# A change to a kernel

A Trainium2 kernel in raw Bass. Each change is traced through the code before it is run; then its result is given, and at the end why.

## The inputs

From the reference program:

~~~python
kernel_name = 'mk_xattn_ffn_d2_seqx_r4_6aefb0'
~~~

The reference program's inputs, by name, type and shape:

~~~text
x: float32 [8, 112, 256]
ctx_1024: float32 [8, 375, 256]
mask_SxS2_fk0: float32 [112, 375]
L0_xattn_w_q: float32 [256, 256]
L0_xattn_b_q: float32 [256]
L0_xattn_w_kv: float32 [256, 512]
L0_xattn_b_kv: float32 [512]
L0_xattn_w_out: float32 [256, 256]
L0_xattn_b_out: float32 [256]
L0_ffn_centroids: float32 [8, 256]
L0_ffn_Wp: float32 [256, 256]
L0_ffn_bp: float32 [256]
L0_ffn_W1: float32 [8, 256, 1024]
L0_ffn_b1: float32 [8, 1024]
L0_ffn_W2: float32 [8, 1024, 256]
L0_ffn_b2: float32 [8, 256]
L1_xattn_Wq: float32 [256, 256]
L1_xattn_Wkv: float32 [512, 256]
L1_xattn_Wout: float32 [256, 256]
L1_ffn_w1: float32 [1024, 256]
L1_ffn_conv_w: float32 [1024, 1, 3]
L1_ffn_conv_b: float32 [1024]
L1_ffn_w2: float32 [256, 1024]
~~~

## The kernel

This version passes the check below. Parts that the changes do not touch are left out, as marked.

~~~python
import concourse.bass as bass
from concourse import mybir
from contextlib import ExitStack
F32 = mybir.dt.float32
F32R = mybir.dt.float32r
BF16 = mybir.dt.bfloat16
I32 = mybir.dt.int32
U32 = mybir.dt.uint32
ALU = mybir.AluOpType
ACT = mybir.ActivationFunctionType
AX = mybir.AxisListType
B, S, D = 8, 112, 256
# ... lines 13 to 16 left out
T = B * S
DC = D // 128
HALF = T // 2
E, F = 8, 1024
FC = F // 128
LN_EPS = 1e-5
NR = 2.0 ** 23 * 1.5
GROUPS = 4
NT = (2 * T + E * 127) // 128
def product3(nc, out, w, x, first=True, last=True):
    ins = None
    for k, ((wh, wl), (xh, xl)) in enumerate(zip(w, x)):
        for n, (a, b) in enumerate(((wh, xh), (wh, xl), (wl, xh))):
            ins = nc.tensor.matmul(out, a, b, start=first and k == 0 and n == 0,
                                   stop=last and k == len(w) - 1 and n == 2)
    return ins
def xattn_ffn_kernel(nc, x, ctx, mask, w_q0, b_q0, w_kv0, b_kv0, w_out0, b_out0, centroids, w_p, b_p,
# ... lines 34 to 38 left out
    def pb(name, shape=(128, 512), dt=F32):
        return scope[-1].enter_context(nc.psum_tensor(name, list(shape), dt))
    phase_sems = []
    def sem(name):
        phase_sems.append(nc.alloc_semaphore(name))
        return phase_sems[-1]
# ... lines 45 to 52 left out
    with main:
        x_sb = sb("x_sb", [S, B, D])
        ident = sb("ident", [128, 128])
        ones = sb("ones", [128, 128])
        xn = sb("xn", [S, B, D])
        wu_t = sb("wu_t", [128, DC, F], F32R)
        wd_t = sb("wd_t", [128, FC, D], BF16)
# ... lines 60 to 66 left out
        with setup:
            id_zero = sem("id_zero")
            id_done = sem("id_done")
            with nc.Block() as block:
                @block.gpsimd
                def _(pool):
                    nc.gpsimd.memset(ident[:], 0.0).then_inc(id_zero, 1)
                    nc.gpsimd.memset(ones[:], 1.0).then_inc(id_zero, 1)
# ... lines 75 to 78 left out
        def chain(name):
            s = sem(name)
            n = [0]
            def bind(eng):
                def link(ins):
                    n[0] += 1
                    ins.then_inc(s, 1)
                    eng.wait_ge(s, n[0])
                return link
            return bind
        def attention_layer(tag, scale, sources, transposed, x_from, bias_q, bias_kv, bias_out, mask):
            st = ExitStack()
            scope.append(st)
            with st:
# ... lines 93 to 120 left out
                xnt = sb(f"{tag}_xnt", [128, 2, DC, HALF], F32R)
                qp = sb(f"{tag}_qp", [128, 2, DC, HALF], F32R)
# ... lines 123 to 131 left out
                s = pb(f"{tag}_s", (128, 2048))
                ring = [pb(f"{tag}_ring{i}") for i in range(4)]
# ... lines 134 to 200 left out
                def columns(b):
                    return slice(b * S, (b + 1) * S)
# ... lines 203 to 206 left out
                with nc.Block() as block:
                    @block.sync
                    def _(sp):
# ... lines 210 to 220 left out
                        def load_x(half):
                            bs = slice(4 * half, 4 * half + 4)
                            sp.dma_start(x_sb[:, bs], x_from.rearrange("b s d -> s b d")[:, bs]).then_inc(x_in[half], 16)
# ... lines 224 to 254 left out
                    def _(pool):
# ... lines 256 to 280 left out
                        def biased(b):
                            wait_read(pool, "bo")
                            pool.wait_ge(xn_out, 4 if b < 4 else 8)
                            g_.tensor_tensor(x_sb[:, b], x_sb[:, b], bo_all[:], ALU.add).then_inc(x_biased, 1)
# ... lines 285 to 326 left out
                    def _(act):
# ... lines 328 to 367 left out
                        def normal(half, c):
# ... lines 369 to 371 left out
                            a.activation(xnt[:, 0, c], bank("xt", half, c)[:, 0:HALF], ACT.Copy).then_inc(xt_hi, 1)
                        def queries(half, m):
                            wait_filled(act, "q", half, m)
                            src = bank("q", half, m)[:, 0:HALF]
# ... lines 376 to 382 left out
                        def odd_heads(half, m):
                            act.wait_ge(side_out, 1)
                            cols = slice(half * HALF, (half + 1) * HALF)
# ... lines 386 to 418 left out
                        a.activation(tick[:, 2:3], ones[0:1, 0:1], ACT.Exp)
# ... lines 420 to 478 left out
                    def _(dve):
                        v = nc.vector
                        def moments(half):
# ... lines 482 to 484 left out
                            for b in bs:
                                v.bn_stats(stats[:, b], x_sb[:, b]).then_inc(stats_out, 1)
# ... lines 487 to 489 left out
                        def normal(half):
                            dve.wait_ge(rstd_out, half + 1)
                            for b in range(4 * half, 4 * half + 4):
                                v.tensor_scalar(xn[:, b], x_sb[:, b], mv[:, b, 0:1], rstd[:, b:b + 1], ALU.subtract,
                                                ALU.mult).then_inc(xn_out, 1)
                        def weight(n, which):
# ... lines 496 to 499 left out
                            if which < 2:
                                for e in range(2):
                                    ins = v.tensor_tensor(by_row_group(lo, e), head_sorted(src, e),
                                                          by_row_group(hi, e).bitcast(F32), ALU.subtract)
                            else:
                                ins = v.tensor_tensor(lo, src, hi.bitcast(F32), ALU.subtract)
                            ins.then_inc(is_read("wt", which) if transposed else w_lo, 1)
# ... lines 507 to 510 left out
                        def first_keys(m):
                            dve.wait_ge(k_first, m + 1)
                            src, hi, lo = bank("k", 0, m)[:, 0:SKP], kp[:, 0, 0, m].bitcast(F32), kp[:, 0, 1, m]
                            if mask is None:
                                ins = v.scalar_tensor_tensor(lo, src, b_col[:, DC + m:DC + m + 1], hi, ALU.add, ALU.subtract)
                            else:
                                ins = v.tensor_tensor(lo, src, hi, ALU.subtract)
                            ins.then_inc(is_read("k", 0, m), 1)
                        def turned_x(half, c):
                            dve.wait_ge(xt_hi, DC * half + c + 1)
                            v.tensor_tensor(xnt[:, 1, c], bank("xt", half, c)[:, 0:HALF], xnt[:, 0, c].bitcast(F32),
                                            ALU.subtract).then_inc(is_read("xt", half, c), 1)
                        def queries(half, m):
                            dve.wait_ge(q_hi, DC * half + m + 1)
                            src, hi, lo = bank("q", half, m)[:, 0:HALF], qp[:, 0, m].bitcast(F32), qp[:, 1, m]
                            if mask is None:
                                ins = v.scalar_tensor_tensor(lo, src, b_col[:, m:m + 1], hi, ALU.add, ALU.subtract)
                            else:
                                ins = v.tensor_tensor(lo, src, hi, ALU.subtract)
                            ins.then_inc(is_read("q", half, m), 1)
                        def even_heads(half, m):
                            cols = slice(half * HALF, (half + 1) * HALF)
# ... lines 533 to 537 left out
                        def maxima(t, i):
                            dve.wait_ge(s_filled, t + 1)
                            pair = slice(2 * i, 2 * i + 2)
                            if mask is None:
                                v.reduce_max(mx[:, t % 2, pair], s[0:S].rearrange("p (r n) -> p r n", r=4)[:, pair, 0:SK],
                                             AX.X).then_inc(max_raw, 1)
                            else:
                                if t >= 2:
                                    wait_filled(dve, "et", t - 2, 2)
                                for r in (2 * i, 2 * i + 1):
                                    v.memset(tick[:, r % 2:r % 2 + 1], 0.0)
                                    ins = v.tensor_tensor_reduce(
                                        out=es[:, t % 2, r, 0:SK], in0=s[0:S, r * 512:r * 512 + SK], in1=mask_sb[:], scale=1.0,
                                        scalar=-3.0e38, op0=ALU.add, op1=ALU.max, accum_out=mx[:, t % 2, r:r + 1])
                                ins.then_inc(max_raw, 1)
                            dve.wait_ge(max_raw, 2 * t + i + 1)
                            v.tensor_scalar(shift[:, t % 2, pair], mx[:, t % 2, pair], -scale, None, ALU.mult)\
# ... lines 555 to 569 left out
                        def add(b):
                            wait_filled(dve, "y", b)
                            if mask is None:
                                dve.wait_ge(x_biased, b + 1)
                            v.tensor_tensor(x_sb[:, b, :], x_sb[:, b, :], bank("y", b)[0:S, 0:D], ALU.add)\
                                .then_inc(is_read("y", b), 1)
# ... lines 576 to 641 left out
                    def _(pe):
# ... lines 643 to 657 left out
                        def biases():
                            pe.wait_ge(row_out, 2)
                            wait_free(pe, "bias")
                            for i in range(2 * DC):
                                nc.tensor.matmul(bank("bias")[:, 2 * i:2 * i + 2], b_turned[0:1, i * 128:(i + 1) * 128],
                                                 ones[0:1, 0:2], start=True, stop=True)
                            for c in range(DC):
                                last = nc.tensor.matmul(bank("bias")[:, 64 + c * S:64 + (c + 1) * S],
                                                        b_row[0:1, 2 * D + c * 128:2 * D + (c + 1) * 128], ones[0:1, 0:S],
# ... lines 667 to 708 left out
                        def turned_x(half, c):
                            pe.wait_ge(xn_out, 4 * half + 4)
                            wait_free(pe, "xt", half, c)
                            for i in range(4):
                                last = nc.tensor.transpose(bank("xt", half, c)[:, i * S:(i + 1) * S],
                                                           xn[:, 4 * half + i, c * 128:(c + 1) * 128], ident[0:S, 0:S])
                            last.then_inc(is_filled("xt", half, c), 1)
                        def queries(half, m):
# ... lines 717 to 720 left out
                            product(bank("q", half, m)[:, 0:HALF], [(wr[:, 0, 0, k, ms], wr[:, 1, 0, k, ms]) for k in range(DC)],
                                    [(xnt[:, 0, k], xnt[:, 1, k]) for k in range(DC)]).then_inc(is_filled("q", half, m), 1)
                        def scores(t):
# ... lines 724 to 733 left out
                            for n, (i, j) in enumerate(((0, 0), (0, 1), (1, 0))):
                                for r in range(4):
                                    rows = slice(32 * r, 32 * r + 32)
                                    last = nc.tensor.matmul(s[0:S, r * 512:r * 512 + SKP], qz[rows, e, i, c, columns(b)],
# ... lines 738 to 844 left out
        def experts_phase():
            st = ExitStack()
            scope.append(st)
            with st:
# ... lines 849 to 925 left out
                hb = [pb(f"ex_h{i}", (128, 1024)) for i in range(2)]
                yb = [pb(f"ex_y{i}") for i in range(2)]
                tb = [pb(f"ex_t{i}") for i in range(2)]
# ... lines 929 to 987 left out
                with nc.Block() as block:
# ... lines 989 to 1079 left out
                    def _(act):
                        a = nc.scalar
                        a.activation(cen_sq, cen[:], ACT.Square, accum_out=cen_s[:, 0:1]).then_inc(cen_ss, 1)
                        a.activation(tick[:], ones[0:1, 0:1], ACT.Gelu)
# ... lines 1084 to 1108 left out
                        for half in range(2):
# ... lines 1110 to 1114 left out
                            act.dma_start(xn_rows.rearrange("(b s) d -> s b d", s=S)[:, bs], xn[:, bs]).then_inc(xn_kept, 16)
# ... lines 1116 to 1133 left out
                        for n in range(4):
                            act.wait_ge(wt_ps, n + 1)
                            dst = wu_t[:, n] if n < 2 else wd_t[:, 4 * (n - 2):4 * (n - 1)].rearrange("p c d -> p (c d)")
                            a.activation(dst, hb[n % 2][:], ACT.Copy).then_inc(wt_out, 1)
                    @block.vector
                    def _(dve):
                        link = link_dve(dve)
                        v = nc.vector
                        for b in range(B + 2):
                            if b < B:
                                v.bn_stats(stats[:, b], x_sb[:, b]).then_inc(stats_out, 1)
# ... lines 1145 to 1147 left out
                            if b >= 2:
                                dve.wait_ge(rstd_out, b - 1)
                                v.tensor_scalar(xn[:, b - 2], x_sb[:, b - 2], mv[:, b - 2, 0:1], rstd[:, b - 2:b - 1],
# ... lines 1151 to 1194 left out
                        link(v.tensor_scalar(n_tiles[:], n_tiles[:], NR, NR, ALU.add, ALU.subtract))
# ... lines 1196 to 1209 left out
                        link(v.tensor_scalar(tile_f[:], tile_f[:], NR, NR, ALU.add, ALU.subtract))
# ... lines 1211 to 1270 left out
                        for n, w in enumerate((wu, wd)):
                            flat = w[:].rearrange("p a b -> p (a b)")
                            link(v.tensor_scalar(flat, flat, wrec[:, n:n + 1], NR, ALU.mult, ALU.add))
                            link(v.tensor_scalar(flat, flat, NR, -1.0, ALU.subtract, ALU.max))
                            v.tensor_scalar(flat, flat, 1.0, None, ALU.min).then_inc(wq_out, 1)
                        for b in range(B):
                            dve.wait_ge(back_in[b], 32)
                            for j in range(2):
                                if j:
                                    dve.wait_ge(added, 2 * b + 1)
                                v.scalar_tensor_tensor(x_sb[:, b], back[:, j, b], share[:, j, b:b + 1], x_sb[:, b],
                                                       ALU.mult, ALU.add).then_inc(added, 1)
                    @block.tensor
                    def _(pe):
# ... lines 1285 to 1293 left out
                        def turned_x(b):
# ... lines 1295 to 1297 left out
                            for c in range(DC):
                                last = nc.tensor.transpose(wide4[b % 4][:, c * S:(c + 1) * S], xn[:, b, c * 128:(c + 1) * 128],
# ... lines 1300 to 1325 left out
                        for m in range(DC):
                            last = nc.tensor.matmul(tb[1][0:S, 32:32 + E], ones[:, 0:S], cen_t2[:, m], start=m == 0, stop=m == 1)
# ... lines 1328 to 1349 left out
                        def turn(i):
                            pe.wait_ge(xg_in[i % 3], 16 * (i // 3 + 1))
                            if i >= 2:
                                pe.wait_ge(xg_out, i - 1)
                            for c in range(DC):
                                last = nc.tensor.transpose(tb[i % 2][:, c * 128:(c + 1) * 128],
                                                           xg[:, i % 3, c * 128:(c + 1) * 128], ident[:])
                            last.then_inc(xg_ps, 1)
                        def up(i):
                            pe.wait_ge(xg_out, i + 1)
                            pe.wait_ge(w1_in[i % 3], 16 * (i // 3 + 1))
                            if i >= 2:
                                pe.wait_ge(h_out, 2 * i - 2)
                            for f in range(FC):
                                for k in range(DC):
                                    last = nc.tensor.matmul(hb[i % 2][:, f * 128:(f + 1) * 128],
                                                            w1_s[:, i % 3, k, f * 128:(f + 1) * 128],
                                                            xg_t[:, i % 2, k * 128:(k + 1) * 128], start=k == 0, stop=k == 1)
                                if f % 4 == 3:
                                    last.then_inc(h_ps, 1)
                        def down(i):
                            pe.wait_ge(h_out, 2 * i + 2)
                            pe.wait_ge(w2_out, i + 1)
                            if i >= 2:
                                pe.wait_ge(e_out, i - 1)
                            for f in range(FC):
                                last = nc.tensor.matmul(yb[i % 2][:, 0:D], h_t[:, i % 2, f], w2_s[:, i % 2, f * D:(f + 1) * D],
                                                        start=f == 0, stop=f == FC - 1)
                            last.then_inc(e_ps, 1)
                        pe.wait_ge(source_out, 1)
                        turn(0)
                        turn(1)
                        up(0)
                        for i in range(NT):
                            if i + 2 < NT:
                                turn(i + 2)
                            if i + 1 < NT:
                                up(i + 1)
                            down(i)
                        pe.wait_ge(ws_out, 2)
                        pe.wait_ge(xg_out, NT)
                        nc.tensor.matmul(tb[0][:, 0:2], ones[:], wsum[:], start=True, stop=True).then_inc(ws_ps, 1)
                        pe.wait_ge(h_out, 2 * NT)
                        for n in range(4):
                            pe.wait_ge(wq_out, n // 2 + 1)
                            if n >= 2:
                                pe.wait_ge(wt_out, n - 1)
                            for i in range(8):
                                if n < 2:
                                    src = wu[:, i, n * 128:(n + 1) * 128]
                                else:
                                    c = 4 * (n - 2) + i // 2
                                    src = wd[:, i % 2, c * 128:(c + 1) * 128]
                                last = nc.tensor.transpose(hb[n % 2][:, i * 128:(i + 1) * 128], src, ident[:])
                            last.then_inc(wt_ps, 1)
            end_phase()
        def bit_ffn_phase():
            st = ExitStack()
            scope.append(st)
            with st:
                HB = B // 2
                cw = sb("cw", [128, FC, 3])
                cb = sb("cb", [128, FC])
                stats = sb("bf_stats", [S, B, 6])
                mv = sb("bf_mv", [S, B, 2])
                std = sb("bf_std", [S, B])
                rstd = sb("bf_rstd", [S, B])
                shift_x = sb("bf_shift_x", [S, B])
                am = sb("bf_am", [S, 2, B])
                rs = sb("bf_rs", [S, 2, B])
                dq = sb("bf_dq", [S, 2, B])
                xr = sb("bf_xr", [S, B, D])
                xh_t = sb("bf_xh_t", [128, 2, DC, T], F32R)
                conv = sb("bf_conv", [128, 2, HB, S])
                hs = sb("bf_hs", [128, FC, T])
                hr = sb("bf_hr", [128, 2, HALF])
                hq = sb("bf_hq", [128, FC, T], BF16)
                peak = sb("bf_peak", [S, B, FC])
                diag = sb("bf_diag", [S, B, S])
                tick = sb("bf_tick", [1, 1])
# ... lines 1430 to 1442 stand in the diff
                t_lo = sem("bf_t_lo")
                u_ps = sem("bf_u_ps")
                c_mid = sem("bf_c_mid")
                c_left = sem("bf_c_left")
                c_right = sem("bf_c_right")
                s_out = sem("bf_s_out")
                m_out = sem("bf_m_out")
                a_ps = sem("bf_a_ps")
                a_out = sem("bf_a_out")
                dg = sem("bf_dg")
                r_ps = sem("bf_r_ps")
                hr_out = sem("bf_hr_out")
                hq_out = sem("bf_hq_out")
                d_ps = sem("bf_d_ps")
                d_out = sem("bf_d_out")
                stored = sem("bf_stored")
                link_dve = chain("bf_dve_chain")
                def batches(half):
                    return range(HB * half, HB * half + HB)
                def columns(half):
                    return slice(half * HALF, (half + 1) * HALF)
                with nc.Block() as block:
                    @block.sync
                    def _(sp):
                        sp.dma_start(cw[:], conv_w.rearrange("(c p) o k -> p c (o k)", p=128)).then_inc(c_in, 16)
                        sp.dma_start(cb[:], conv_b.rearrange("(c p) -> p c", p=128),
                                     allow_slow_non_contiguous=True).then_inc(c_in, 16)
                        for half in range(2):
                            sp.wait_ge(d_out, HB * half + HB)
                            bs = slice(HB * half, HB * half + HB)
                            sp.dma_start(out.rearrange("b s d -> s b d")[:, bs], x_sb[:, bs]).then_inc(stored, 16)
                        sp.wait_ge(stored, 32)
                    @block.scalar
                    def _(act):
                        a = nc.scalar
                        act.wait_ge(var_out, 1)
                        a.activation(std[:], mv[:, :, 1], ACT.Sqrt).then_inc(std_out, 1)
                        a.activation(tick[:], ones[0:1, 0:1], ACT.Silu)
                        act.wait_ge(shift_out, 2)
                        for b in range(B):
                            a.activation(xn[:, b], x_sb[:, b], ACT.Identity, bias=shift_x[:, b:b + 1],
                                         scale=rstd[:, b:b + 1]).then_inc(xn_out, 1)
                        act.wait_ge(c_in, 32)
                        def upper(half):
                            act.wait_ge(t_ps, half + 1)
                            a.activation(xh_t[:, 0, :, columns(half)],
                                         pt[:].rearrange("p (c n) -> p c n", c=2)[:, :, 0:HALF], ACT.Copy).then_inc(t_hi, 1)
                        def middle(half, j):
                            n = FC * half + j
                            act.wait_ge(u_ps, n + 1)
                            if n >= 2:
                                act.wait_ge(s_out, n - 1)
                            a.activation(conv[:, n % 2].rearrange("p b s -> p (b s)"), pu[n % 3][:, 0:HALF], ACT.Identity,
                                         bias=cb[:, j:j + 1], scale=cw[:, j, 1:2]).then_inc(c_mid, 1)
                        def silu(half, j):
                            n = FC * half + j
                            act.wait_ge(c_right, n + 1)
                            a.activation(hs[:, j, columns(half)], conv[:, n % 2].rearrange("p b s -> p (b s)"),
                                         ACT.Silu).then_inc(s_out, 1)
                        def diagonal(half):
                            act.wait_ge(a_out, half + 1)
                            for b in batches(half):
                                last = a.activation(diag[:, b], ident[0:S, 0:S], ACT.Identity, scale=rs[:, 1, b:b + 1])
                            last.then_inc(dg, 1)
                        for half in range(2):
                            upper(half)
                            middle(half, 0)
                            for j in range(FC):
                                if j + 1 < FC:
                                    middle(half, j + 1)
                                silu(half, j)
                                if half and j == 3:
                                    diagonal(0)
                        diagonal(1)
                    @block.vector
                    def _(dve):
                        link = link_dve(dve)
                        v = nc.vector
                        for b in range(B):
                            v.bn_stats(stats[:, b], x_sb[:, b]).then_inc(stats_out, 1)
                        for b in range(B):
                            dve.wait_ge(stats_out, b + 1)
                            v.bn_aggr(mv[:, b], stats[:, b]).then_inc(stats_out, 1)
                        dve.wait_ge(stats_out, 2 * B)
                        v.tensor_scalar(mv[:, :, 1], mv[:, :, 1], LN_EPS, None, ALU.add).then_inc(var_out, 1)
                        dve.wait_ge(std_out, 1)
                        v.reciprocal(rstd[:], std[:]).then_inc(shift_out, 1)
                        dve.wait_ge(shift_out, 1)
                        v.scalar_tensor_tensor(shift_x[:], mv[:, :, 0], -1.0, rstd[:], ALU.mult, ALU.mult).then_inc(shift_out, 1)
                        def scales(which, half, wide_am, am_of):
                            bs = slice(HB * half, HB * half + HB)
                            link(v.tensor_reduce(am[:, which, bs], wide_am, AX.X, ALU.max, apply_absolute_value=True))
                            link(v.tensor_scalar(am[:, which, bs], am[:, which, bs], 1e-5, None, ALU.max))
                            link(v.reciprocal(rs[:, which, bs], am[:, which, bs]))
                            link(v.tensor_scalar(dq[:, which, bs], am[:, which, bs], wmean[0:S, am_of:am_of + 1], 1.0 / 127.0,
                                                 ALU.mult, ALU.mult))
                            return v.tensor_scalar(rs[:, which, bs], rs[:, which, bs], 127.0, None, ALU.mult)
                        def quantized(half):
                            dve.wait_ge(xn_out, HB * half + HB)
# ... lines 1542 to 1549 stand in the diff
                        def lower(half):
                            dve.wait_ge(t_hi, half + 1)
                            v.tensor_tensor(xh_t[:, 1, :, columns(half)],
                                            pt[:].rearrange("p (c n) -> p c n", c=2)[:, :, 0:HALF],
                                            xh_t[:, 0, :, columns(half)].bitcast(F32), ALU.subtract).then_inc(t_lo, 1)
                        def taps(half, j):
                            n = FC * half + j
                            u = pu[n % 3][:, 0:HALF].rearrange("p (b s) -> p b s", b=HB)
                            dve.wait_ge(c_mid, n + 1)
                            v.scalar_tensor_tensor(conv[:, n % 2, :, 1:S], u[:, :, 0:S - 1], cw[:, j, 0:1], conv[:, n % 2, :, 1:S],
                                                   ALU.mult, ALU.add).then_inc(c_left, 1)
                            dve.wait_ge(c_left, n + 1)
                            v.scalar_tensor_tensor(conv[:, n % 2, :, 0:S - 1], u[:, :, 1:S], cw[:, j, 2:3],
                                                   conv[:, n % 2, :, 0:S - 1], ALU.mult, ALU.add).then_inc(c_right, 1)
                        def highest(half, j):
                            n = FC * half + j
                            dve.wait_ge(a_ps, n + 1)
                            v.tensor_reduce(peak[:, HB * half:HB * half + HB, j], pa[n % 2][0:S, :].rearrange("p (b f) -> p b f", b=HB),
                                            AX.X, ALU.max, apply_absolute_value=True).then_inc(m_out, 1)
                        def token_scale(half):
                            dve.wait_ge(m_out, FC * half + FC)
                            scales(1, half, peak[:, HB * half:HB * half + HB], 1).then_inc(a_out, 1)
# ... lines 1572 to 1590 stand in the diff
                        for j in range(FC):
                            taps(1, j)
                            if j < 2:
                                highest(0, FC - 2 + j)
                            if j >= 2:
                                highest(1, j - 2)
                            if j == 2:
                                token_scale(0)
                            if j >= 5:
# ... lines 1600 to 1612 stand in the diff
                    def _(pe):
                        def turned(half):
                            pe.wait_ge(xh_out, HB * half + HB)
                            if half:
                                pe.wait_ge(t_lo, half)
                            for c in range(DC):
                                for i, b in enumerate(batches(half)):
                                    last = nc.tensor.transpose(pt[:, c * 512 + i * S:c * 512 + (i + 1) * S],
                                                               xr[:, b, c * 128:(c + 1) * 128], ident[0:S, 0:S])
                            last.then_inc(t_ps, 1)
                        def up(half, j):
                            n = FC * half + j
                            if j == 0:
                                pe.wait_ge(t_lo, half + 1)
                            if n >= 3:
                                pe.wait_ge(c_right, n - 2)
                            for k in range(DC):
                                for part in range(2):
                                    last = nc.tensor.matmul(pu[n % 3][:, 0:HALF], wu_t[:, k, j * 128:(j + 1) * 128],
                                                            xh_t[:, part, k, columns(half)], start=k + part == 0,
                                                            stop=k + part == 2)
                            last.then_inc(u_ps, 1)
                        def highest(half, j):
                            n = FC * half + j
                            pe.wait_ge(s_out, n + 1)
                            if n >= 2:
                                pe.wait_ge(m_out, n - 1)
                            for i, b in enumerate(batches(half)):
                                last = nc.tensor.transpose(pa[n % 2][0:S, i * 128:(i + 1) * 128], hs[:, j, b * S:(b + 1) * S],
                                                           ident[:])
# ... lines 1643 to 1660 stand in the diff
                            if j >= 2:
                                highest(0, j - 2)
                        turned(1)
                        for j in range(FC):
                            up(1, j)
                            if j < 2:
                                highest(0, FC - 2 + j)
                            if j >= 2:
                                highest(1, j - 2)
                            if j == 5:
# ... lines 1671 to 1683 stand in the diff
        attention_layer("a0", DH ** -0.5, by_row((w_q0, w_kv0[:, 0:D], w_kv0[:, D:2 * D], w_out0)), False, x,
                        b_q0, b_kv0, b_out0, None)
        experts_phase()
        attention_layer("a1", D ** -0.5, by_row((w_q1, w_kv1[0:D], w_kv1[D:2 * D], w_out1)), True, None,
                        None, None, None, mask)
        bit_ffn_phase()
_INS = ["x", "ctx_1024", "mask_SxS2_fk0", "L0_xattn_w_q", "L0_xattn_b_q", "L0_xattn_w_kv", "L0_xattn_b_kv",
        "L0_xattn_w_out", "L0_xattn_b_out", "L0_ffn_centroids", "L0_ffn_Wp", "L0_ffn_bp", "L0_ffn_W1", "L0_ffn_b1",
        "L0_ffn_W2", "L0_ffn_b2", "L1_xattn_Wq", "L1_xattn_Wkv", "L1_xattn_Wout", "L1_ffn_w1", "L1_ffn_conv_w",
        "L1_ffn_conv_b", "L1_ffn_w2"]
def kernel(**inputs):
    import numpy as _np
    import concourse.bacc as _bacc
    from concourse import mybir as _mybir
    from concourse.bass_utils import run_bass_kernel_spmd as _run
    nc = _bacc.Bacc("TRN2", target_bir_lowering=False, num_devices=1)
    arrays, args = {}, []
    for name in _INS:
        a = _np.ascontiguousarray(inputs[name])
        arrays[f"in_{name}"] = a
        args.append(nc.dram_tensor(f"in_{name}", a.shape, _mybir.dt.from_np(a.dtype), kind="ExternalInput").ap())
    args.append(nc.dram_tensor("out_x", (B, S, D), _mybir.dt.float32, kind="ExternalOutput").ap())
    xattn_ffn_kernel(nc, *args)
    r = _run(nc, [arrays], core_ids=[0])
    return r.results[0]["out_x"]
~~~

## The check

Each version is built for the chip and then run in the instruction-level simulator with its race detector on. The run must end, and the outputs must be finite and agree with the reference within bounds. A version can fail by a data race, a semaphore race, a deadlock, NaN or inf, wrong values, a read of memory that it has not written, or a refusal by the build. The simulator fills memory that was never written with NaN and refuses most reads of bytes that still belong to an earlier tile.

## Change 1, to the kernel above

~~~diff
--- before.py
+++ after.py
@@ -1430,13 +1430,15 @@
                 pt = pb("bf_t", (128, 1024))
                 pu = [pb(f"bf_u{i}") for i in range(3)]
                 pa = [pb(f"bf_a{i}") for i in range(2)]
-                pr = pb("bf_r")
+                pr = [pb("bf_r"), pa[1]]
+                pd = [[pt[:, 0:512], pt[:, 512:1024]] * 2, [pu[0], pu[1], pu[2], pa[0]]]
                 c_in = sem("bf_c_in")
                 stats_out = sem("bf_stats_out")
                 var_out = sem("bf_var_out")
                 std_out = sem("bf_std_out")
                 shift_out = sem("bf_shift_out")
                 xn_out = sem("bf_xn_out")
+                xq_out = sem("bf_xq_out")
                 xh_out = sem("bf_xh_out")
                 t_ps = sem("bf_t_ps")
                 t_hi = sem("bf_t_hi")
@@ -1542,8 +1544,9 @@
                             bs = slice(HB * half, HB * half + HB)
                             link(scales(0, half, xn[:, bs], 0))
                             for b in batches(half):
-                                ins = v.tensor_scalar(xr[:, b], xn[:, b], rs[:, 0, b:b + 1], NR, ALU.mult, ALU.add)
-                            link(ins)
+                                v.tensor_scalar(xr[:, b], xn[:, b], rs[:, 0, b:b + 1], NR, ALU.mult, ALU.add).then_inc(xq_out, 1)
+                        def dequantized(half):
+                            dve.wait_ge(xq_out, HB * half + HB)
                             for b in batches(half):
                                 v.tensor_scalar(xr[:, b], xr[:, b], NR, dq[:, 0, b:b + 1], ALU.subtract, ALU.mult)\
                                     .then_inc(xh_out, 1)
@@ -1572,19 +1575,22 @@
                         def rounded(half, j):
                             n = FC * half + j
                             dve.wait_ge(r_ps, half + 1)
-                            v.tensor_tensor(hr[:, n % 2], hs[:, j, columns(half)], pr[:, 0:HALF], ALU.mult).then_inc(hr_out, 1)
+                            v.tensor_tensor(hr[:, n % 2], hs[:, j, columns(half)], pr[half][:, 0:HALF], ALU.mult).then_inc(hr_out, 1)
                             dve.wait_ge(hr_out, n + 1)
                             v.tensor_scalar(hq[:, j, columns(half)], hr[:, n % 2], NR, NR, ALU.add, ALU.subtract).then_inc(hq_out, 1)
                         def add(b):
                             dve.wait_ge(d_ps, b + 1)
-                            v.scalar_tensor_tensor(x_sb[:, b, :], pt[0:S, (b % 2) * 512:(b % 2) * 512 + D], dq[:, 1, b:b + 1],
+                            v.scalar_tensor_tensor(x_sb[:, b, :], pd[b // HB][b % HB][0:S, 0:D], dq[:, 1, b:b + 1],
                                                    x_sb[:, b, :], ALU.mult, ALU.add).then_inc(d_out, 1)
                         quantized(0)
+                        dequantized(0)
                         quantized(1)
                         lower(0)
                         dve.wait_ge(c_in, 32)
                         for j in range(FC):
                             taps(0, j)
+                            if j == 2:
+                                dequantized(1)
                             if j >= 2:
                                 highest(0, j - 2)
                         lower(1)
@@ -1600,13 +1606,14 @@
                                 rounded(0, j - 5)
                         for j in range(FC - 2, FC):
                             highest(1, j)
+                        token_scale(1)
                         for j in range(3, FC):
                             rounded(0, j)
-                        token_scale(1)
-                        for b in batches(0):
-                            add(b)
                         for j in range(FC):
                             rounded(1, j)
+                            if j in (3, 5):
+                                add(j - 3)
+                                add(j - 2)
                         for b in batches(1):
                             add(b)
                     @block.tensor
@@ -1643,18 +1650,30 @@
                             last.then_inc(a_ps, 1)
                         def spread(half):
                             pe.wait_ge(dg, half + 1)
-                            nc.tensor.matmul(pr[:, 0:HALF], ones[0:S, :],
+                            if half:
+                                pe.wait_ge(m_out, 2 * FC)
+                            nc.tensor.matmul(pr[half][:, 0:HALF], ones[0:S, :],
                                              diag[:, HB * half:HB * half + HB].rearrange("p b s -> p (b s)"),
                                              start=True, stop=True).then_inc(r_ps, 1)
-                        def down(b):
-                            if b >= 2:
-                                pe.wait_ge(d_out, b - 1)
-                            else:
-                                pe.wait_ge(t_lo, 2)
-                            for j in range(FC):
-                                last = nc.tensor.matmul(pt[0:S, (b % 2) * 512:(b % 2) * 512 + D], hq[:, j, b * S:(b + 1) * S],
-                                                        wd_t[:, j], start=j == 0, stop=j == FC - 1)
-                            last.then_inc(d_ps, 1)
+                        def down(pair):
+                            pe.wait_ge(hq_out, FC)
+                            for b in (2 * pair, 2 * pair + 1):
+                                if b >= 2:
+                                    pe.wait_ge(d_out, b - 1)
+                                else:
+                                    pe.wait_ge(t_lo, 2)
+                                for j in range(FC):
+                                    last = nc.tensor.matmul(pd[0][b][0:S, 0:D], hq[:, j, b * S:(b + 1) * S], wd_t[:, j],
+                                                            start=j == 0, stop=j == FC - 1)
+                                last.then_inc(d_ps, 1)
+                        def down_last(j):
+                            pe.wait_ge(hq_out, FC + j + 1)
+                            for i in range(HB):
+                                b = HB + i
+                                last = nc.tensor.matmul(pd[1][i][0:S, 0:D], hq[:, j, b * S:(b + 1) * S], wd_t[:, j],
+                                                        start=j == 0, stop=j == FC - 1)
+                                if j == FC - 1:
+                                    last.then_inc(d_ps, 1)
                         turned(0)
                         for j in range(FC):
                             up(0, j)
@@ -1671,13 +1690,14 @@
                                 spread(0)
                         for j in range(FC - 2, FC):
                             highest(1, j)
-                        pe.wait_ge(hq_out, FC)
-                        for b in batches(0):
-                            down(b)
                         spread(1)
-                        pe.wait_ge(hq_out, 2 * FC)
-                        for b in batches(1):
-                            down(b)
+                        down(0)
+                        pe.wait_ge(m_out, 2 * FC)
+                        for j in range(3):
+                            down_last(j)
+                        down(1)
+                        for j in range(3, FC):
+                            down_last(j)
             end_phase()
         def by_row(weights):
             return [w.rearrange("(c p) n -> p c n", p=128) for w in weights]
~~~

### Trace

1. Hunks in the diff's order.
 - PSUM names: `pr` becomes `[bf_r, pa[1]]`. `pd` is `[pt low, pt high] * 2` for half 0 and `[pu[0], pu[1], pu[2], pa[0]]` for half 1. New semaphore `xq_out`.
 - `quantized` loses `link(ins)` and its second loop. That loop becomes `dequantized(half)`, which waits on `xq_out`.
 - `rounded` reads `pr[half]`; `add` reads `pd[b // HB][b % HB]`.
 - Vector order: `dequantized(0)` stands between the two `quantized` calls, and `dequantized(1)` comes after `taps(0, 2)`.
 - Vector tail: `token_scale(1)` moves ahead of `rounded(0, 3..7)`. `add(0..3)` go inside the `rounded(1, j)` loop at j = 3 and 5.
 - Tensor: `spread(1)` waits `m_out` 16 and writes `pa[1]`. `down(pair)` and `down_last(j)` replace `down(b)`. The new order is spread(1), down(0), down_last 0-2, down(1), down_last 3-7.

2. Shapes and banks. `pt` is (128, 1024) fp32, two banks; `pu` three, `pa` two, `bf_r` one: eight, as before, and nothing is allocated anew. Each `pd` entry is a whole bank, so `[0:S, 0:D]` takes 112 partitions by 256 columns (1 KiB). The list `[a, b] * 2` has four entries, matching b = 0..3. `pr[half][:, 0:HALF]` is 448 columns (1792 bytes), inside a bank. Every printed use of `pr` in the phase is indexed now. Engine and memory rules: TensorE writes PSUM, and VectorE reads one PSUM operand in `rounded` and in `add`. Legal.

3. Quantize path. Is `rs` visible when `xr` is formed? `link(scales(0, half, ...))` waits for the last `rs` write, and the `dq` write inside `scales` is linked as well. The four `xr` writes raise `xq_out` to 4; `dequantized(0)` waits `HB*0+HB` = 4. `quantized(1)` raises it to 8; `dequantized(1)` waits 8. A DVE read-after-write needs a semaphore according to the Trainium skill's VectorE page, and each one here has it. The removed `link(ins)` reduces the chain count in Python too, since `n[0]` counts only calls made, so later link waits stay exact.

4. Can the delayed `dequantized(1)` starve anyone? `turned(1)` waits `xh_out` 8 and stands after up(0, 7) and highest(0, 5) on TensorE. DVE reaches `dequantized(1)` after taps(0, 2), which needs `c_mid` 3, hence `u_ps` 3. up(0, 2) needs only `t_lo` 1, and n = 2 is below the `c_right` wait. highest(0, 0) precedes up(0, 3) in the queue and waits `s_out` 1, which follows taps(0, 0). No wait on this path needs half 1 of `xr`. The in-place write touches batches 4..7 only, while turned(0) reads 0..3. No overlap.

5. `spread(1)` into `pa[1]`. The last user of `pa[1]` is highest(1, 7), n = 15, and its DVE reduce raises `m_out` to 16. `pe.wait_ge(m_out, 2 * FC)` is 16. The earlier reader n = 13 raised it to 14. After that `pa[1]` is written by nothing else: half 1 of `pd` takes `pa[0]`. So `rounded(1, j)` reads an unchanged bank after `r_ps` 2.
 The old wait on `hq_out` 8 ahead of spread(1) is gone. Does spread(1) then overwrite what `rounded(0, j)` reads? No: `pr[0]` is `bf_r`, a separate bank, which also removes a collision between the write and those reads.

6. Does spread(1) ever start? It needs `dg` 2, from diagonal(1), which needs `a_out` 2, from `token_scale(1)`. That needs `m_out` 16, and it now sits directly after highest(1, 7) on DVE. TensorE issued highest(1, 7) before spread(1). No cycle. `token_scale(1)` writes batches 4..7 of `am`, `rs`, `dq`, while diagonal(0) reads `rs` of 0..3.

7. down(0). It waits `hq_out` 8. DVE produces rounded(0, 0..2) in the loop and 3..7 afterwards, all needing only `r_ps` 1. Batches 0 and 1 wait `t_lo` 2: lower(1) has read `pt`, and lower(1) itself waited `t_hi` 2, so ACT's read is over too. The groups are start at j = 0 and stop at 7 in pt low and pt high, one per bank; `d_ps` becomes 1, then 2.

8. down_last(0..2). The banks are `pu[0..2]` and `pa[0]`. Are their readers done? The last `pu` uses are n = 13 (pu[1]), 14 (pu[2]), 15 (pu[0]). taps(1, 7) raises `c_right` to 16; silu(1, 7) waits for that before raising `s_out` to 16; TensorE waited `s_out` 16 in highest(1, 7). ACT's own reads in `middle` precede through `c_mid`. For `pa[0]`, n = 14 raised `m_out` to 15, and TensorE waits for 16. All are free.
 The waits are `hq_out` 9, 10, 11, from rounded(1, 0), (1, 1), (1, 2). `hq_out` rises only in that order, since DVE runs all of half 0 first.

9. Open accumulation groups. Four groups stay open across down(1). The Trainium skill's PSUM page says a start clears bits of the whole 2 KiB bank in the quadrants written. down(1) starts only in the two `pt` banks, and the four open groups each own a separate bank. Starts occur once per bank, at j = 0 in down_last. j = 3..7 accumulates with start False onto set bits. Sums stay intact.

10. down(1) against the adds. b = 2 waits `d_out` 1, b = 3 waits `d_out` 2. DVE: rounded(1, 0..3), then add(0) on `d_ps` 1 and add(1) on 2, which give `d_out` 1, 2. rounded(1, 3) needs nothing beyond `r_ps` 2. TensorE then writes pt low after add(0) has finished reading; add(1) meanwhile reads pt high, another bank. `d_ps` becomes 3, 4. DVE does rounded(1, 4), (1, 5), then add(2), add(3) on 3, 4: both come from down(1), which wants only add(0) and add(1). No cycle.

11. Tail. down_last(3..7) waits `hq_out` 12..16. hq 12, 13, 14 come before add(2) on DVE, and 15, 16 after it; down(1) already stands ahead on TensorE, so the adds cannot hold it. At j = 7 each i raises `d_ps`: 5, 6, 7, 8 for batches 4..7. add(4) reads `pu[0]` at `d_ps` 5 while TensorE finishes `pu[1]`, another bank. Total `d_ps` is 8 and total `d_out` is 8. Every step of `d_ps` comes from TensorE in batch order, so no wait can be met by a foreign increment.

12. Could DVE's reads of `pa[1]` in rounded(1, j) collide with down_last's writes in `pa[0]`? The banks differ, and the PSUM page names bank by quadrant as the collision unit. Closed.

13. Remaining vector neighbours. `hr[:, n % 2]`: rounded n = 8 now follows n = 7 directly; it writes slot 0, last read by n = 6. DVE is a strict FIFO, and `hr_out` 8 was waited before n = 7's second instruction, after that n = 6 read had been issued in order; the same distance holds for every pair inside half 0. `dq[:, 1, b]` for the adds is linked in both `token_scale` calls. The output store waits `d_out` 4 and 8, with adds issued in batch order, so x_sb 0..3 are complete at 4; later adds write 4..7 only.

14. Weighing. No fault emerged: the arithmetic is unchanged, counts agree (`xq_out` 8, `hq_out` 16, `d_ps` 8, `r_ps` 2) and the orders have no cycle. The riskiest new access is down_last's write to the `pu` banks and `pa[0]`, with spread(1)'s write to `pa[1]` beside it; `pe.wait_ge(m_out, 2 * FC)` together with `s_out` 16 closes both. The forecast is a pass.

Verdict before the run: it passes the check (chance of passing: 90 in 100).

### Result

The version passed the check. It also gave the right result on a Trainium2 chip.

## Why change 1 passed

A near version failed with a data race:

~~~text
PsumBankConflict: PSUM bank conflict (core 0): PE WRITE(bf_r) and the earlier DVE READ(bf_r) both use PSUM bank 7, partitions 0-31, and nothing orders them: the earlier instruction is DVE instruction #1120 and engine PE is only synchronized with DVE instructions through #1117.
Prior Instruction I-10577 : DVE TensorTensor wait:S[bf_r_ps]>=1 out=[dt.float32@bf_hr_set:[[896, 128], [1, 448]]] in=[dt.float32@bf_hs_set+3584:[[7168, 128], [1, 448]], dt.float32@bf_r_set:[[512, 128], [1, 448]]] op=AluOpType.mult  update:S[bf_hr_out]++1
[cut]
~~~

From that version to this one:

~~~diff
--- before.py
+++ after.py
@@ -1431,5 +1431,5 @@
                 pu = [pb(f"bf_u{i}") for i in range(3)]
                 pa = [pb(f"bf_a{i}") for i in range(2)]
-                pr = pb("bf_r")
+                pr = [pb("bf_r"), pa[1]]
                 pd = [[pt[:, 0:512], pt[:, 512:1024]] * 2, [pu[0], pu[1], pu[2], pa[0]]]
                 c_in = sem("bf_c_in")
@@ -1576,5 +1576,5 @@
                             n = FC * half + j
                             dve.wait_ge(r_ps, half + 1)
-                            v.tensor_tensor(hr[:, n % 2], hs[:, j, columns(half)], pr[:, 0:HALF], ALU.mult).then_inc(hr_out, 1)
+                            v.tensor_tensor(hr[:, n % 2], hs[:, j, columns(half)], pr[half][:, 0:HALF], ALU.mult).then_inc(hr_out, 1)
                             dve.wait_ge(hr_out, n + 1)
                             v.tensor_scalar(hq[:, j, columns(half)], hr[:, n % 2], NR, NR, ALU.add, ALU.subtract).then_inc(hq_out, 1)
@@ -1651,5 +1651,7 @@
                         def spread(half):
                             pe.wait_ge(dg, half + 1)
-                            nc.tensor.matmul(pr[:, 0:HALF], ones[0:S, :],
+                            if half:
+                                pe.wait_ge(m_out, 2 * FC)
+                            nc.tensor.matmul(pr[half][:, 0:HALF], ones[0:S, :],
                                              diag[:, HB * half:HB * half + HB].rearrange("p b s -> p (b s)"),
                                              start=True, stop=True).then_inc(r_ps, 1)
~~~

The place that could most easily break is `spread(1)`. The change removes `pe.wait_ge(hq_out, FC)` from before it and moves `token_scale(1)` ahead of `rounded(0, 3..7)`, so diagonal(1) can raise `dg` to 2 while VectorE still reads half 0's scales.

The near version kept one `pr` in `bf_r`. Its message names a PE write of `bf_r` against DVE #1120, a `TensorTensor` that waits `bf_r_ps` >= 1. Its `hs` offset 3584 is 4 * 896, so it is the multiply of `rounded(0, 4)`. PE was synchronized only through #1117. Two instructions of `rounded(0, 3)` fit between, so #1117 is likely the last of `token_scale(1)`, which `dg` covers.

In this version `pr = [pb("bf_r"), pa[1]]` and `pr[half]` send the second spread to another bank, so no wait on `rounded(0, j)` is needed. `pa[1]` is free: its last reader, highest(1, 7), raises `m_out` to 16, and `pe.wait_ge(m_out, 2 * FC)` waits for it. `pd` for half 1 takes `pa[0]`, never `pa[1]`. The deciding rule, that two engines on one bank and quadrant must be ordered, is in the message and in the Trainium skill's PSUM page.

The trace in hindsight. The forecast was right. Step 5 decided it: it noticed that the old wait on `hq_out` 8 was gone, asked whether spread(1) overwrites what `rounded(0, j)` reads, and closed that with the separate bank and `m_out` 16. That is exactly the hazard the near version met. Steps 8 to 10 closed the reuse of `pu`, `pa[0]` and the `pt` banks, and the run agrees. No step rested on left-out lines. The pass settles the doubts on cycles and open groups for the simulator, and the chip run gave the right result.

To carry over. When a reordering drops a wait before a TensorE write to PSUM, list every VectorE read of that bank that the wait covered, and check that each is still ordered or that the write now goes to a bank whose last reader is waited for.
